# A change to a kernel

A Trainium2 kernel in raw Bass. Each change is traced through the code before it is run; then its result is given, and at the end why.

## The inputs

From the reference program:

~~~python
kernel_name = 'mk_seq_postln_d4_jaxref_r8_66d21c'
~~~

The reference program's inputs, by name, type and shape:

~~~text
L0_attn_tokens: float32 [8, 256, 128]
L0_attn_norm_w: float32 [128]
L0_attn_a: float32 [16, 64, 64]
L0_attn_b: float32 [16, 8, 64]
L0_attn_c: float32 [16, 64, 8]
L0_attn_skip: float32 [16, 8]
L0_attn_w_out: float32 [128, 128]
L0_attn_b_out: float32 [128]
L0_ffn_router_w: float32 [8, 128]
L0_ffn_w1: float32 [8, 128, 256]
L0_ffn_w2: float32 [8, 256, 128]
L1_attn_latent_queries: float32 [1, 64, 16, 8]
L1_attn_W_k: float32 [128, 128]
L1_attn_W_v: float32 [128, 128]
L1_attn_W_g: float32 [1024, 128]
L1_attn_W_p: float32 [128, 128]
L1_ffn_gate_w: float32 [64, 128]
L1_ffn_gate_bias: float32 [64]
L1_ffn_eg_w: float32 [64, 64, 128]
L1_ffn_eu_w: float32 [64, 64, 128]
L1_ffn_ed_w: float32 [64, 128, 64]
L1_ffn_sg_w: float32 [128, 128]
L1_ffn_su_w: float32 [128, 128]
L1_ffn_sd_w: float32 [128, 128]
L2_attn_Wq: float32 [128, 128]
L2_attn_Wk: float32 [128, 128]
L2_attn_Wv: float32 [128, 256]
L2_attn_Wg: float32 [128, 256]
L2_attn_Wgk: float32 [128, 4]
L2_attn_bgk: float32 [4]
L2_attn_Wo: float32 [256, 128]
L2_attn_gnorm_w: float32 [64]
L2_ffn_router_w: float32 [160, 128]
L2_ffn_expert_bias: float32 [160]
L2_ffn_w_gate: float32 [160, 64, 128]
L2_ffn_w_down: float32 [160, 128, 64]
L2_ffn_w_gate_shared: float32 [64, 128]
L2_ffn_w_down_shared: float32 [128, 64]
L3_attn_ln1_w: float32 [6, 128]
L3_attn_ln1_b: float32 [6, 128]
L3_attn_wq: float32 [6, 128, 128]
L3_attn_wk: float32 [6, 128, 128]
L3_attn_wv: float32 [6, 128, 128]
L3_attn_wo: float32 [6, 128, 128]
L3_attn_bo: float32 [6, 128]
L3_attn_ln2_w: float32 [6, 128]
L3_attn_ln2_b: float32 [6, 128]
L3_attn_w1: float32 [6, 128, 512]
L3_attn_w2: float32 [6, 512, 128]
L3_ffn_router_prob: float32 [4, 256, 4]
L3_ffn_norm_w: float32 [128]
L3_ffn_norm_b: float32 [128]
L3_ffn_q_w: float32 [128, 128]
L3_ffn_q_b: float32 [128]
L3_ffn_k_w: float32 [128, 128]
L3_ffn_k_b: float32 [128]
L3_ffn_v_w: float32 [128, 128]
L3_ffn_v_b: float32 [128]
L3_ffn_o_w: float32 [128, 128]
L3_ffn_o_b: float32 [128]
~~~

## The kernel

This version passes the check below. Parts that the changes do not touch are left out, as marked.

~~~python
from contextlib import ExitStack
import numpy as np
import concourse.bass as bass
from concourse import mybir
STAGES = '01234567'
F32 = mybir.dt.float32
BF16 = mybir.dt.bfloat16
F16 = mybir.dt.float16
ALU = mybir.AluOpType
ACT = mybir.ActivationFunctionType
AX = mybir.AxisListType
B, T, C = 8, 256, 128
# ... lines 13 to 44 left out
def layernorm_phase(nc, S, src, dst, eps=LN_EPS, gain=None, shift=None, out=None, sync=None, pool=None, ready=None):
# ... lines 46 to 51 left out
    with (nc.sbuf_tensor(f"ln_stat{S.sems.n}", [P, NT, 6], F32) as stats,
# ... lines 53 to 61 left out
        def _(pe):
# ... lines 63 to 67 left out
            if out is None:
# ... lines 69 to 74 left out
        def _(dve):
# ... lines 76 to 93 left out
            def normalise(g):
                for i in range(4 * g, 4 * g + 4):
                    last = nc.vector.tensor_scalar(rows[:, i, :], ps[:, g, i % 4 * C:(i % 4 + 1) * C], mv[:, i, 0:1],
                                                   rstd[:, i:i + 1], ALU.subtract, ALU.mult)
# ... lines 98 to 106 left out
            if out is None:
                for g in range(G + 1):
# ... lines 109 to 112 left out
                    if g > 0:
                        cut = slice((g - 1) * QW, g * QW)
                        dve.wait_ge(high_s, g)
                        nc.vector.tensor_tensor(S.x_lo[:, cut], dst[:, cut], S.x_hi[:, cut], ALU.subtract)
        @block.scalar
        def _(act):
# ... lines 119 to 128 left out
            if ready is not None:
                act.wait_ge(*ready)
            if out is None:
                for g in range(G):
                    act.wait_ge(back, g + 1)
                    q = dst[:, g * QW:(g + 1) * QW]
                    if gain is None:
# ... lines 136 to 139 left out
        def _(engine):
            if pool is not None:
                pool(engine)
        @block.sync
        def _(sp):
            if sync is not None:
                sync(sp)
            if out is not None:
# ... lines 148 to 152 left out
def l0_attn(nc, S, A):
# ... lines 154 to 158 left out
    with ExitStack() as ctx:
# ... lines 160 to 243 left out
        def _(pool):
# ... lines 245 to 247 left out
            nc.gpsimd.tensor_tensor(b_s[32:64], b_w[32:64], b_s[32:64], ALU.subtract).then_inc(b_s_done, 1)
# ... lines 249 to 252 left out
            nc.gpsimd.tensor_tensor(c_lo, c_w[:], c_hi, ALU.subtract).then_inc(c_done, 1)
# ... lines 254 to 368 left out
        def _(dve):
# ... lines 370 to 384 left out
            def xn_low(g):
                dve.wait_ge(xn_s, g + 1)
                nc.vector.tensor_tensor(by_parity(xn_lo, g), by_time(xnT, g), by_parity(xn_hi, g), ALU.subtract)\
# ... lines 388 to 392 left out
            nc.vector.tensor_tensor(at_lo, a_t[:], at_hi, ALU.subtract).then_inc(atlo_s, 1)
# ... lines 394 to 400 left out
            for t in range(T):
                for g in range(2):
                    dve.wait_ge(full_done[g], t + 1)
                    cut = slice(g * W, (g + 1) * W)
                    nc.vector.tensor_tensor(s_lo[:, t % (2 * K), cut], s_full[:, g, t % 2, :],
                                            s_hi[:, t % (2 * K), cut], ALU.subtract).then_inc(lo_done[g], 1)
# ... lines 407 to 416 left out
class Router:
    def __init__(self, nc, S, ctx, tag, E, EX, rows, w_router, top_k, score, weigh, bias=None, groups=None):
        def sb(name, shape, dt=F32):
            return ctx.enter_context(nc.sbuf_tensor(f"{tag}_{name}", shape, dt))
        self.nc, self.S, self.E, self.EX, self.rows, self.w_router, self.top_k = nc, S, E, EX, rows, w_router, top_k
# ... lines 422 to 441 left out
    def sync(self, sp):
        sp.dma_start(self.wr[:], self.w_router).then_inc(self.got, 16)
        if self.bias is not None:
            sp.dma_start(self.bias_sb[:], self.bias).then_inc(self.got, 16)
    def tensor(self, pe, seed):
        nc, ps, E = self.nc, self.S.psum, self.E
        pe.wait_ge(self.got, 16 if self.bias is None else 32)
# ... lines 449 to 496 left out
    def vector(self, dve):
# ... lines 498 to 516 left out
        def scores(h):
            half = self.halves[h]
            wide = self.bias_sb[:].unsqueeze(1).broadcast_to([P, NT // 2, E])
            if self.bias is not None:
# ... lines 521 to 543 left out
        def weights(h):
# ... lines 545 to 548 left out
            if self.weigh == "softmax":
                choose(h, sc, E, top_k, TAKEN, self.replaced)
                nc.vector.tensor_tensor(chosen, self.replaced[:, half, 0:E], values, ALU.not_equal)
                nc.vector.tensor_tensor(raw[:, half, :], values, self.top[:, half, 0:1].broadcast_to([P, NT // 2, E]),
                                        ALU.subtract).then_inc(self.biased, 1)
# ... lines 554 to 557 left out
            else:
                choose(h, sc, E, top_k, 0.0, self.replaced)
                nc.vector.tensor_tensor(chosen, values, self.replaced[:, half, 0:E], ALU.subtract)
# ... lines 561 to 575 left out
def experts_phase(nc, S, ctx, tag, weights, halves, func, gated, UB, route):
# ... lines 577 to 620 left out
    with nc.Block(no_gpsimd_drain=True) as block:
# ... lines 622 to 641 left out
        def _(pool):
            if halves:
                nc.gpsimd.memset(comb[:, 0, :], 1.0).then_inc(comb_got[0], 16)
            def low(at, k):
                pool.wait_ge(hi_done, at(k // NQ, NQ, k % NQ + 1))
                nc.gpsimd.tensor_tensor(hw_lo[:, k % HB, :], weighted(k), hw_hi[:, k % HB, :], ALU.subtract)\
                    .then_inc(lo_pool, 1)
            def body(at, turn, first):
                for s in range(UB):
# ... lines 651 to 656 left out
                    nc.gpsimd.tensor_tensor(w_lo[:, s, :], stage[:, s, :], w_hi[:, s, :], ALU.subtract)\
# ... lines 658 to 665 left out
        def _(pe):
            route.tensor(pe, open_sums)
            def product(out, cols, s, n):
                cut = slice(n * QW, (n + 1) * QW)
                for a, b in ((w_hi, x_hi), (w_hi, x_lo), (w_lo, x_hi)):
                    last = nc.tensor.matmul(out, a[:, s, cols], b[:, cut], start=(a is w_hi and b is x_hi),
                                            stop=(a is w_lo))
# ... lines 673 to 725 left out
        def _(dve):
            route.vector(dve)
            def low(at, k):
                dve.wait_ge(hi_done, at(k // NQ, NQ, k % NQ + 1))
                nc.vector.tensor_tensor(hw_lo[:, k % HB, :], weighted(k), hw_hi[:, k % HB, :], ALU.subtract)\
# ... lines 731 to 774 left out
def wait(eng, sem, j, k, unroll=2):
    if not isinstance(j, int):
        eng.wait_ge(sem, j * unroll + k)
    elif k > 0:
        eng.wait_ge(sem, k)
def split_on(dve, sem, count, hi, lo, full):
    nc = dve.bass
    nc.vector.tensor_copy(hi, full).then_inc(sem, 1)
    dve.wait_ge(sem, count)
    return nc.vector.tensor_tensor(lo, full, hi, ALU.subtract)
# ... lines 785 to 789 left out
def l1_attn(nc, S, A):
# ... lines 791 to 797 left out
    with (nc.sbuf_tensor("la_w", [P, WN], F32) as w,
# ... lines 799 to 817 left out
        with (nc.sbuf_tensor("la_kc", [P, 2, 512], F32) as kc,
# ... lines 819 to 852 left out
            def _(dve):
# ... lines 854 to 877 left out
                for b in range(B):
                    dve.wait_ge(v_high, b + 1)
                    for n in range(NCH):
                        r = slice(n * L, (n + 1) * L)
                        last = nc.vector.tensor_tensor(v_lo[r, b, :, n, 0:2 * D],
                                                       ps[r, 4 + b % 4, 0:P].rearrange("p (c d) -> p c d", c=NP),
                                                       v_hi[r, b, :, n, 0:2 * D], ALU.subtract)
# ... lines 885 to 887 left out
        with (nc.sbuf_tensor("lb_mx", [P, 2, NP * NCH], F32) as mx,
# ... lines 889 to 942 left out
            def _(dve):
                def step(j, k):
                    if live(j, k, B):
# ... lines 946 to 951 left out
                        nc.vector.tensor_tensor(z[:, q, :].rearrange("p (c n) -> p c n", n=L), s4,
                                                mx[:, q, :].unsqueeze(2).broadcast_to([P, NP * NCH, L]), ALU.subtract)\
                            .then_inc(sub_s, 1)
                    if live(j, k - 1, B):
                        q = (k - 1) % 2
                        wait(dve, t_hi, j, k)
                        nc.vector.tensor_tensor(pt_lo[:, q, :], turned, pt_hi[:, q, :], ALU.subtract).then_inc(t_lo, 1)
                    if live(j, k - 2, B):
# ... lines 960 to 977 left out
                        nc.vector.tensor_tensor(lo, o[:, :, 1, :], hi, ALU.subtract).then_inc(at_s, 1)
# ... lines 979 to 984 left out
        with (nc.sbuf_tensor("lc_mx", [P, 2, H], F32) as mx,
# ... lines 986 to 1040 left out
            def _(dve):
                def step(j, k):
                    if live(j, k, NT):
# ... lines 1044 to 1049 left out
                        nc.vector.tensor_tensor(z[:, q, :].rearrange("p (c n) -> p c n", n=L), g3,
                                                mx[:, q, :].unsqueeze(2).broadcast_to([P, H, L]), ALU.subtract)\
                            .then_inc(sub_s, 1)
                    if live(j, k - 1, NT):
                        q = (k - 1) % 2
                        wait(dve, t_hi, j, k)
                        nc.vector.tensor_tensor(et_lo[:, q, :], turned, et_hi[:, q, :], ALU.subtract).then_inc(t_lo, 1)
# ... lines 1057 to 1085 left out
def l2_attn(nc, S, A):
    H, DK, DV = 4, 32, 64
    HV = H * DV
    TB = T // P
# ... lines 1090 to 1092 left out
    with ExitStack() as ctx:
# ... lines 1094 to 1117 left out
        with (nc.sbuf_tensor("lg_w", [P, WN], F32) as w,
# ... lines 1119 to 1185 left out
            def _(dve):
# ... lines 1187 to 1191 left out
                for n in range(NQ):
                    cut = slice(n * QW, (n + 1) * QW)
                    dve.wait_ge(qk_hi, n + 1)
                    for h in range(H):
                        r = slice(h * DK, (h + 1) * DK)
                        nc.vector.tensor_tensor(q_lo[r, h, cut], ps[r, n, :], q_hi[r, h, cut], ALU.subtract)
                    nc.vector.tensor_tensor(k_lo[:, cut], ps[:, 4 + n, :], k_hi[:, cut], ALU.subtract).then_inc(qk_lo, 1)
                for i in range(NT):
# ... lines 1200 to 1202 left out
                    nc.vector.tensor_tensor(v_lo[:, i, :], ps[:, a, 0:HV], v_hi[:, i, :], ALU.subtract).then_inc(v_done, 1)
# ... lines 1204 to 1210 left out
                nc.vector.tensor_tensor(z[:], z[:], lg[:], ALU.subtract).then_inc(log_s, 1)
# ... lines 1212 to 1222 left out
        with (nc.sbuf_tensor("lh_dec", [P, 2, PAIRS], F32) as dec,
# ... lines 1224 to 1282 left out
            def _(dve):
                def step(j, k):
                    if live(j, k, B * H):
# ... lines 1286 to 1288 left out
                        for a, (lo, hi) in enumerate(((0, T), (T, PAIRS))):
                            mine = G[:, a, bass.ds(seq, 1), h:h + 1].rearrange("p b h -> p (b h)")
                            last = nc.vector.tensor_scalar(dec[:, k % 2, lo:hi], ps[:, k % 2, lo:hi], mine, 0.0,
                                                           ALU.subtract, ALU.min)
# ... lines 1293 to 1300 left out
                    if live(j, k - 2, B * H):
                        wait(dve, hi_s, j, k - 1, U)
                        nc.vector.tensor_tensor(at_lo[:, (k - 2) % 4, :], at[:, k % 2, :], at_hi[:, (k - 2) % 4, :],
                                                ALU.subtract).then_inc(lo_s, 1)
# ... lines 1305 to 1315 left out
        with (nc.sbuf_tensor("li_sd", [P, NT, H], F32) as sd,
# ... lines 1317 to 1327 left out
            def _(dve):
# ... lines 1329 to 1336 left out
                for n in range(NQ):
                    dve.wait_ge(t_hi, n + 1)
                    nc.vector.tensor_tensor(on_lo[:, n], ps[:, 2 * (n % 2):2 * (n % 2) + 2, :], on_hi[:, n],
                                            ALU.subtract).then_inc(t_lo, 1)
# ... lines 1341 to 1362 left out
def l3_attn(nc, S, A):
    DEPTH = A["lj_w"].shape[0]
    H, DH, FF = 8, 16, 4
# ... lines 1366 to 1371 left out
    with ExitStack() as ctx:
# ... lines 1373 to 1381 left out
        q, qm, qs, qr = sb("lj_q", [P, NT * H, DH]), sb("lj_qm", [P, NT * H]), sb("lj_qs", [P, NT * H]), sb("lj_qr", [P, NT * H])
# ... lines 1383 to 1441 left out
        def _(pool):
            def split(layer, n):
# ... lines 1444 to 1450 left out
                nc.gpsimd.tensor_tensor(w_lo[:, layer % 2, run], w[:, layer % 2, run], w_hi[:, layer % 2, run],
                                        ALU.subtract).then_inc(w_split, 1)
            for n in range(3):
                split(0, n)
            for g, layer, step in turns():
                at = norm_at(layer, step, "lo")
                if at and 0 <= at[1] - at[0] < DEPTH:
# ... lines 1458 to 1461 left out
                    nc.gpsimd.tensor_tensor(x_lo[:, cut(g)], y[:, cut(g)], x_hi[:, cut(g)], ALU.subtract)\
# ... lines 1463 to 1465 left out
                if g == 0 and step == STEP["mixlo"]:
                    pool.wait_ge(mix_high, layer + 1)
                    nc.gpsimd.tensor_tensor(mix_lo[:], mix[:], mix_hi[:], ALU.subtract).then_inc(mix_low, 1)
                if step == STEP["qmul"]:
                    run = cut(g, HG)
                    pool.wait_ge(q_rec, nth(layer, g))
                    nc.gpsimd.tensor_tensor(q[:, run, :], q[:, run, :], qr[:, run].unsqueeze(2).broadcast_to([P, HG, DH]),
# ... lines 1473 to 1577 left out
        def _(act):
            nc.scalar.preload_act_table_set("natural_log_exp_and_others")
# ... lines 1580 to 1638 left out
        def _(dve):
            dve.wait_ge(got, 32)
            for g, layer, step in turns():
# ... lines 1642 to 1658 left out
                if layer < DEPTH and step == STEP["bnm"]:
                    dve.wait_ge(in_rstd[1], nth(layer + 1, g))
                    for i in range(4 * g, 4 * g + 4):
                        last = nc.vector.tensor_scalar(rows[:, cut(i, C)], top[:, i % 4 * C:(i % 4 + 1) * C], mv[:, i, 0:1],
                                                       rstd[:, i:i + 1], ALU.subtract, ALU.mult)
# ... lines 1664 to 1670 left out
                if step == STEP["qsub"]:
                    heads, run = low.rearrange("p (g d) -> p g d", d=DH), cut(g, HG)
# ... lines 1673 to 1675 left out
                    nc.vector.tensor_tensor(q[:, run, :], heads, qm[:, run].unsqueeze(2).broadcast_to([P, HG, DH]),
                                            ALU.subtract).then_inc(q_sub, 1)
                if step == STEP["qsum"]:
                    run = cut(g, HG)
                    dve.wait_ge(q_exp, nth(layer, g))
                    nc.vector.tensor_reduce(qs[:, run], q[:, run, :], AX.X, ALU.add).then_inc(q_sum, 1)
                    dve.wait_ge(q_sum, nth(layer, g))
                    nc.vector.reciprocal(qr[:, run], qs[:, run]).then_inc(q_rec, 1)
                if step == STEP["own"]:
                    dve.wait_ge(k_exp, nth(layer, g))
                    nc.vector.reciprocal(k_rec[:, pair], k_sum[:, pair]).then_inc(k_recs, 1)
                    dve.wait_ge(c_up, nth(layer, g))
                    nc.vector.tensor_tensor(c[:, cut(g, 2 * P)].rearrange("p (b d) -> p b d", b=2),
                                            top[:, 0:2 * P].rearrange("p (b d) -> p b d", b=2),
                                            own[:].unsqueeze(1).broadcast_to([P, 2, P]), ALU.mult).then_inc(c_on, 1)
                if step == STEP["cw"]:
                    dve.wait_ge(k_recs, nth(layer, g))
                    dve.wait_ge(w_up, nth(layer, g))
                    nc.vector.tensor_tensor(cw[:, cut(g, 2 * P)].rearrange("p (b d) -> p b d", b=2),
                                            top[:, 2 * P:4 * P].rearrange("p (b d) -> p b d", b=2),
                                            k_rec[:, pair].unsqueeze(2).broadcast_to([P, 2, P]), ALU.mult).then_inc(w_on, 1)
                if step == STEP["xa"]:
                    dve.wait_ge(y_up, nth(layer, g))
                    nc.vector.scalar_tensor_tensor(out=xT[:, cut(g)], in0=low, scalar=cols[:, layer, 2:3],
                                                   in1=(xT if layer else x0)[:, cut(g)], op0=ALU.add, op1=ALU.add)\
                        .then_inc(x_att, 1)
                for k in range(FF):
                    if step == STEP[f"l{k}"]:
                        dve.wait_ge(h_high[k], nth(layer, g))
                        nc.vector.scalar_tensor_tensor(out=h_lo[:, g, k, :], in0=low, scalar=0.0, in1=h_hi[:, g, k, :],
                                                       op0=ALU.max, op1=ALU.subtract).then_inc(h_low[k], 1)
                if step == STEP["xf"]:
                    dve.wait_ge(down, nth(layer, g))
                    if layer == DEPTH - 1:
                        dve.wait_ge(x_both, nth(0, g))
                    nc.vector.scalar_tensor_tensor(out=xT[:, cut(g)], in0=top, scalar=1.0 - SLOPE,
                                                   in1=(x0 if layer == DEPTH - 1 else xT)[:, cut(g)],
                                                   op0=ALU.mult, op1=ALU.add).then_inc(x_ffn, 1)
def l3_ffn(nc, S, A):
    H, DH, E = 8, 16, 4
    HG, QT = H // 4, T // E
    TB = T // P
    W32 = 32
    SC = C ** -0.5
    ps = S.psum
    WT = (2 * HG + 1) * E + 5
    WN = WT * P
    QUADS = B * HG
    PAIRS = 2 * QUADS
    with ExitStack() as ctx:
        def sb(name, shape, dt=F32):
            return ctx.enter_context(nc.sbuf_tensor(name, shape, dt))
        w = sb("lq_w", [P, WN])
        w_hi, w_lo = sb("lq_whi", [P, WN], F16), sb("lq_wlo", [P, WN], F16)
        cols, v_b, sel = sb("lq_cols", [P, 2 + 2 * HG + E]), sb("lq_vb", [P, P]), sb("lq_sel", [P, P])
        ones = sb("lq_ones", [P, P], BF16)
        x2 = sb("lq_x2", [P, N])
        q_hi, q_lo, k_hi, k_lo = (sb(f"lq_{n}", [P, 2, HG, 2 * T], F16) for n in ("qhi", "qlo", "khi", "klo"))
        v = sb("lq_v", [P, 2, 2 * TB, H, W32])
        neg = sb("lq_neg", [P, 2, 4, TB])
        neg_parts = sb("lq_negparts", [P, 2, TB, 4, W32], BF16)
        neg_rows = sb("lq_negrows", [P, 2, T], BF16)
        e = sb("lq_e", [P, 4, 2, TB, T])
        u_sb = sb("lq_u", [P, 2, HG, T])
        logs, rec, o = sb("lq_logs", [P, HG * T]), sb("lq_rec", [P, HG * T]), sb("lq_o", [P, HG * T])
        o_hi, o_lo = sb("lq_ohi", [P, HG * T], F16), sb("lq_olo", [P, HG * T], F16)
        cols_got, w_got, rest_got, w_hi_s, w_lo_s = S.sems.new("lq_cols_got", "lq_w_got", "lq_rest_got", "lq_w_hi", "lq_w_lo")
        def load(sp):
            sp.dma_start(cols[:], A["lq_cols"]).then_inc(cols_got, 16)
            sp.dma_start(w[:], A["lq_w"]).then_inc(w_got, 16)
            sp.dma_start(v_b[:], A["lq_vb"]).then_inc(rest_got, 16)
            sp.dma_start(sel[:], A["lq_sel"]).then_inc(rest_got, 16)
            sp.wait_ge(rest_got, 32)
        def split(pool):
            nc.gpsimd.memset(v[:], 0.0)
            nc.gpsimd.memset(ones[:], 1.0)
            nc.gpsimd.memset(neg_parts[:], 0.0)
            pool.wait_ge(cols_got, 16)
            for n in range(E):
                c = 2 + 2 * HG + n
                quarter = [t[:].rearrange("p (b n t) -> p n b t", b=B, n=E)[:, n] for t in (x2, S.xT)]
                nc.gpsimd.tensor_scalar(quarter[0], quarter[1], 2.0, cols[:, c:c + 1], ALU.mult, ALU.add)
            pool.wait_ge(w_got, 16)
            nc.gpsimd.tensor_copy(w_hi[:], w[:]).then_inc(w_hi_s, 1)
            pool.wait_ge(w_hi_s, 1)
            nc.gpsimd.tensor_tensor(w_lo[:], w[:], w_hi[:], ALU.subtract).then_inc(w_lo_s, 1)
            nc.gpsimd.memset(v[:, :, :, :, DH:DH + 1], 1.0)
            pool.wait_ge(w_lo_s, 1)
        layernorm_phase(nc, S, S.xT, S.rT, gain=cols[:, 0:1], shift=cols[:, 1:2], sync=load, pool=split, ready=(cols_got, 16))
        def weight(n):
            return w_hi[:, n * P:(n + 1) * P], w_lo[:, n * P:(n + 1) * P]
        q_up, k_up, v_up, q_hi_s, k_hi_s, q_lo_s, k_lo_s, v_s, s_up, max_s, neg_hi_s, neg_s, neg_up, neg_on, t_up, exp_s = \
            S.sems.new(*(f"lq_{n}" for n in (
                "q_up", "k_up", "v_up", "q_hi", "k_hi", "q_lo", "k_lo", "v_on", "s_up", "max", "neg_hi", "neg", "neg_up",
                "neg_on", "t_up", "exp")))
        u_up, u_on, sums_up, logs_s, rec_s, o_s, o_hi_s, o_lo_s, y_up, y_on = S.sems.new(*(f"lq_{n}" for n in (
            "u_up", "u_on", "sums_up", "logs", "rec", "o", "o_hi", "o_lo", "y_up", "y_on")))
        block = ctx.enter_context(nc.Block(no_gpsimd_drain=True))
        STEPS = PAIRS + 12
        FILLS = {1: ("q", 0), 2: ("k", 0), 3: ("q", 1), 5: ("k", 1), 6: ("v", 0), 7: ("v", 1)}
        FIRST_BANK = {1: 4, 2: 5, 3: 6, 5: 7, 6: 2, 7: 3}
        def wait(eng, sem, count):
            if count > 0:
                eng.wait_ge(sem, count)
        def fills(s):
            if s == -1:
                return [(0, kind, n, FIRST_BANK[at]) for at, (kind, n) in FILLS.items()]
            m = s // 8 + 1
            if s >= 0 and s % 8 in FILLS and m < B // 2:
                return [(m, *FILLS[s % 8], 6)]
            return []
        def pair(p):
            return p if 0 <= p < PAIRS else None
        def quad(s, lag):
            n = (s - lag) // 2
            return n if (s - lag) % 2 == 0 and 0 <= n < QUADS else None
        def batch(s, lag):
            b = (s - lag) // 4
            return b if (s - lag) % 4 == 0 and 0 <= b < B else None
        def heads(p):
            b, a, r = p // 4, p % 4 // 2, p % 2 * 2
            return b, a, [slice(W32 * n, W32 * n + W32) for n in (r, r + 1)]
        def by_quarter(t):
            return t.rearrange("p (b n t) -> p n b t", b=2, n=E)
        @block.tensor
        def _(pe):
            free = {6: (None, 0), 7: (None, 0)}
            def claim(bank, sem, count):
                if bank in free:
                    before, seen = free[bank]
                    if before is not None:
                        pe.wait_ge(before, seen)
                    free[bank] = (sem, count)
            def project(m, kind, n, bank):
                x = [t[:, m * 2 * T:(m + 1) * 2 * T] for t in (S.x_hi, S.x_lo)]
                if kind == "v":
                    claim(bank, v_s, 2 * m + n + 1)
                    for i in range(TB):
                        at = (2 * HG * E + 2 * i) * P
                        last = products(nc, ps[:, bank, i * T:(i + 1) * T],
                                        [t[:, n * T + i * P:n * T + (i + 1) * P] for t in x],
                                        (w_hi[:, at:at + 2 * P], w_lo[:, at:at + 2 * P]))
                    last.then_inc(v_up, 1)
                else:
                    claim(bank, q_lo_s if kind == "q" else k_lo_s, 2 * m + n + 1)
                    for i in range(E):
                        last = products(nc, by_quarter(ps[:, bank, :])[:, i], weight(((kind == "k") * E + i) * HG + n),
                                        [by_quarter(t)[:, i] for t in x])
                    last.then_inc(q_up if kind == "q" else k_up, 1)
            def score_rounds(p):
                b, a, rows = heads(p)
                m, t0 = b // 2 % 2, b % 2 * T
                bank = p % 2 * 2
                out = []
                for i in range(TB):
                    for left, right in ((q_hi, k_hi), (q_hi, k_lo), (q_lo, k_hi)):
                        out.append([(ps[:, bank + j, i * T:(i + 1) * T], left[r, m, a, t0 + i * P:t0 + (i + 1) * P],
                                     right[r, m, a, t0:t0 + T], left is q_hi and right is k_hi, left is q_lo)
                                    for j, r in enumerate(rows)])
                return out
            def turned_rounds(p):
                b, a, rows = heads(p)
                m, t0 = b // 2 % 2, b % 2 * T
                out = []
                for c in range(TB):
                    for left, right in ((k_hi, q_hi), (k_hi, q_lo), (k_lo, q_hi)):
                        out.append([(ps[:, 4 + j, c * T:(c + 1) * T], left[r, m, a, t0 + c * P:t0 + (c + 1) * P],
                                     right[r, m, a, t0:t0 + T], left is k_hi and right is q_hi, False)
                                    for j, r in enumerate(rows)])
                    out.append([(ps[:, 4 + j, c * T:(c + 1) * T], ones[r.start:r.start + 2, :],
                                 neg_rows[r.start:r.start + 2, p // 2 % 2, :], False, True) for j, r in enumerate(rows)])
                return out
            for s in range(-1, STEPS):
                score, turn = pair(s), pair(s - 3)
                scores, turneds = [], []
                if score is not None:
                    b, a, _ = heads(score)
                    if score % 2 == 0 and b % 2 == 0:
                        pe.wait_ge(q_lo_s, 2 * (b // 2) + a + 1)
                        pe.wait_ge(k_lo_s, 2 * (b // 2) + a + 1)
                    if score == 1:
                        pe.wait_ge(v_s, 2)
                    wait(pe, max_s, score - 1)
                    scores = score_rounds(score)
                if turn is not None:
                    pe.wait_ge(neg_on, turn // 2 + 1)
                    wait(pe, exp_s, turn)
                    turneds = turned_rounds(turn)
                for n in range(max(len(scores), len(turneds))):
                    for out, left, right, first, last in (scores[n] if n < len(scores) else []):
                        s_last = nc.tensor.matmul(out, left, right, start=first, stop=last)
                    for out, left, right, first, last in (turneds[n] if n < len(turneds) else []):
                        t_last = nc.tensor.matmul(out, left, right, start=first, stop=last)
                    if scores and n == len(scores) - 1:
                        s_last.then_inc(s_up, 1)
                    if turneds and n == len(turneds) - 1:
                        t_last.then_inc(t_up, 1)
                if (b := batch(s, 8)) is not None:
                    pe.wait_ge(u_on, 2 * b + 2)
                    claim(6, logs_s, b + 1)
                    nc.tensor.matmul(ps[:, 6, :], sel[:], u_sb[:, b % 2].rearrange("p a t -> p (a t)"), start=True, stop=True)\
                        .then_inc(sums_up, 1)
                if (n := quad(s, 2)) is not None:
                    pe.wait_ge(neg_s, n + 1)
                    for i in range(TB):
                        last = nc.tensor.transpose(ps[:, 2, :].bitcast(BF16)[:, i * P:(i + 1) * P],
                                                   neg_parts[:, n % 2, i].rearrange("p r n -> p (r n)"), S.identb[:])
                    last.then_inc(neg_up, 1)
                if (n := quad(s, 5)) is not None:
                    b, a = n // HG, n % HG
                    pe.wait_ge(exp_s, 2 * n + 2)
                    pe.wait_ge(v_s, b + 1)
                    claim(7, u_on, n + 1)
                    for c in range(TB):
                        for r in range(4):
                            last = nc.tensor.matmul(ps[W32 * r:W32 * (r + 1), 7, 0:T], v[:, b // 2 % 2, b % 2 * TB + c, 4 * a + r, :],
                                                    e[:, (2 * n + r // 2) % 4, r % 2, c, :], start=(c == 0), stop=(c == TB - 1))
                    last.then_inc(u_up, 1)
                for m, kind, n, bank in fills(s):
                    project(m, kind, n, bank)
                if (b := batch(s, 10)) is not None:
                    pe.wait_ge(o_lo_s, b + 1)
                    claim(7, y_on, b + 1)
                    at = (2 * HG + 1) * E
                    for n in range(E):
                        for a in range(HG if n == 0 else 1):
                            cut = slice(a * T + n * QT, a * T + (n + 1) * QT)
                            last = products(nc, ps[:, 7, T + n * QT:T + (n + 1) * QT], weight(at), (o_hi[:, cut], o_lo[:, cut]),
                                            first=(a == 0), last=(n > 0 or a == HG - 1))
                            at += 1
# ... lines 1906 to 1911 stand in the diff
                    wait(act, u_up, p // 2 - 1)
                    nc.scalar.activation(e[:, p % 4].rearrange("p h c t -> p (h c t)"),
                                         ps[:, 4:6, :].rearrange("p h t -> p (h t)"), ACT.Exp, scale=SC).then_inc(exp_s, 1)
                if (n := quad(s, 2)) is not None:
                    act.wait_ge(neg_up, n + 1)
                    nc.scalar.activation(neg_rows[:, n % 2, :], ps[:, 2, :].bitcast(BF16)[:, 0:T], ACT.Copy).then_inc(neg_on, 1)
                if (n := quad(s, 5)) is not None:
                    act.wait_ge(u_up, n + 1)
                    wait(act, o_s, n // HG - 1)
                    nc.scalar.activation(u_sb[:, n // HG % 2, n % HG], ps[:, 7, 0:T], ACT.Copy).then_inc(u_on, 1)
                if (b := batch(s, 8)) is not None:
                    act.wait_ge(sums_up, b + 1)
                    nc.scalar.activation(logs[:], ps[:, 6, :], ACT.Ln).then_inc(logs_s, 1)
                    act.wait_ge(logs_s, b + 1)
                    wait(act, o_s, b)
                    nc.scalar.activation(rec[:], logs[:], ACT.Exp, scale=-1.0).then_inc(rec_s, 1)
                if (b := batch(s, 9)) is not None:
                    act.wait_ge(o_s, b + 1)
                    wait(act, y_up, b)
                    nc.scalar.activation(o_hi[:], o[:], ACT.Copy).then_inc(o_hi_s, 1)
                for m, kind, n, bank in fills(s):
                    if kind == "q":
                        act.wait_ge(q_up, 2 * m + n + 1)
                        c = 2 + n
                        nc.scalar.activation(q_hi[:, m % 2, n], ps[:, bank, :], ACT.Identity, bias=cols[:, c:c + 1])\
                            .then_inc(q_hi_s, 1)
                    if kind == "k":
                        act.wait_ge(k_up, 2 * m + n + 1)
                        c = 2 + HG + n
                        nc.scalar.activation(k_hi[:, m % 2, n], ps[:, bank, :], ACT.Identity, bias=cols[:, c:c + 1])\
                            .then_inc(k_hi_s, 1)
# ... lines 1943 to 1956 stand in the diff
                    nc.gpsimd.tensor_tensor(o[:], u_sb[:, b % 2].rearrange("p a t -> p (a t)"), rec[:], ALU.mult).then_inc(o_s, 1)
                if (b := batch(s, 9)) is not None:
                    pool.wait_ge(o_hi_s, b + 1)
                    nc.gpsimd.tensor_tensor(o_lo[:], o[:], o_hi[:], ALU.subtract).then_inc(o_lo_s, 1)
        @block.vector
        def _(dve):
            for s in range(-1, STEPS):
# ... lines 1964 to 1973 stand in the diff
                        c = 2 + n
                        nc.vector.scalar_tensor_tensor(out=q_lo[:, m % 2, n], in0=ps[:, bank, :], scalar=cols[:, c:c + 1],
                                                       in1=q_hi[:, m % 2, n], op0=ALU.add, op1=ALU.subtract).then_inc(q_lo_s, 1)
                    elif kind == "k":
                        dve.wait_ge(k_hi_s, 2 * m + n + 1)
                        c = 2 + HG + n
                        nc.vector.scalar_tensor_tensor(out=k_lo[:, m % 2, n], in0=ps[:, bank, :], scalar=cols[:, c:c + 1],
                                                       in1=k_hi[:, m % 2, n], op0=ALU.add, op1=ALU.subtract).then_inc(k_lo_s, 1)
                    else:
                        dve.wait_ge(v_up, 2 * m + n + 1)
                        for half in range(2):
                            r = slice(half * QT, (half + 1) * QT)
                            src = ps[r, bank, :].rearrange("p (i m) -> p i m", i=TB)[:, :, half * P:(half + 1) * P]
                            last = nc.vector.tensor_tensor(
                                v[r, m % 2, n * TB:(n + 1) * TB, :, 0:DH], src.rearrange("p i (h d) -> p i h d", d=DH),
                                v_b[r].rearrange("p (h d) -> p h d", d=DH).unsqueeze(1).broadcast_to([QT, TB, H, DH]), ALU.add)
                        last.then_inc(v_s, 1)
                if (b := batch(s, 10)) is not None:
                    cut = slice(b * T, (b + 1) * T)
                    dve.wait_ge(y_up, b + 1)
                    nc.vector.tensor_tensor(S.rT[:, cut], ps[:, 7, T:2 * T], x2[:, cut], ALU.add).then_inc(y_on, 1)
def build(nc, A, out):
    S = State()
    S.sems = Sems(nc)
    S.eps = [1e-5, 1e-4, 1.0]
    with (nc.psum_tensor("ps", [P, 8, 512], F32) as ps,
          nc.sbuf_tensor("xT", [P, N], F32) as xT,
          nc.sbuf_tensor("rT", [P, N], F32) as rT,
          nc.sbuf_tensor("x_hi", [P, N], F16) as x_hi,
          nc.sbuf_tensor("x_lo", [P, N], F16) as x_lo,
          nc.sbuf_tensor("ident", [P, P], F32) as ident,
          nc.sbuf_tensor("identb", [P, P], BF16) as identb,
          nc.sbuf_tensor("epsilons", [P, 3], F32) as epsilons):
        S.psum, S.xT, S.rT, S.ident, S.identb, S.epsilons = ps, xT, rT, ident, identb, epsilons
        S.x_hi, S.x_lo = x_hi, x_lo
        S.eps_ap = lambda e: epsilons[:, S.eps.index(e):S.eps.index(e) + 1]
        S.one = S.eps_ap(1.0)
        stages = [l0_attn, l0_ffn, l1_attn, l1_ffn, l2_attn, l2_ffn, l3_attn, l3_ffn]
        for k in STAGES:
            stages[int(k)](nc, S, A)
            if k not in "56":
                layernorm_phase(nc, S, rT, xT, out=out if k == STAGES[-1] else None)
            if k != STAGES[-1]:
                S.sems.give_back()
def layout(I):
    bf16 = mybir.dt.np(BF16)
    L = {}
    f = np.float32
    L["c_ident"] = np.eye(P, dtype=f)
    L["c_identb"] = np.eye(P, dtype=bf16)
    tokens = I["L0_attn_tokens"].reshape(B, 4, 2, 16, 2, C)
    L["L0_attn_rows"] = tokens.transpose(1, 4, 2, 3, 0, 5).reshape(NT, P, C)
    a = np.zeros((2, 64, 8, 2, 64), f)
    b = np.zeros((4, 8, 8, 2, 64), f)
    c = np.zeros((2, 64, 8, 16, 8), f)
    for h in range(16):
        a[h % 2, :, h // 2, h % 2, :] = I["L0_attn_a"][h]
        b[h % 4, :, h // 2, h % 2, :] = I["L0_attn_b"][h]
        c[h % 2, :, h // 2, h, :] = I["L0_attn_c"][h]
    L["L0_attn_a"] = a.reshape(P, 8, P)
    L["L0_attn_b"] = np.concatenate(3 * [b.reshape(32, 8, P)])
    L["L0_attn_c"] = c.reshape(P, 8, P)
    L["L0_attn_w_out"] = I["L0_attn_w_out"].T
    L["L0_attn_cols"] = np.stack([I["L0_attn_norm_w"], I["L0_attn_skip"].reshape(-1), I["L0_attn_b_out"]], axis=1)
    w1 = I["L0_ffn_w1"].reshape(8, P, 2, P).transpose(0, 2, 1, 3).reshape(16, P, P)
    w2 = I["L0_ffn_w2"].reshape(16, P, P)
    L["m0_w"] = np.concatenate([w1, w2], axis=2)
    L["m0_router"] = I["L0_ffn_router_w"].T
    def ups(w):
        return w.reshape(-1, 2, 64, P).transpose(0, 3, 2, 1).reshape(-1, P, P)
    def downs(w):
        return w.reshape(-1, 2, P, 64).transpose(0, 3, 1, 2).reshape(-1, P, P)
    eg = np.concatenate([I["L1_ffn_sg_w"], I["L1_ffn_eg_w"].reshape(-1, P)])
    eu = np.concatenate([I["L1_ffn_su_w"], I["L1_ffn_eu_w"].reshape(-1, P)])
    sd = I["L1_ffn_sd_w"].reshape(P, 2, 64).transpose(1, 0, 2)
    ed = np.concatenate([sd, I["L1_ffn_ed_w"]])
    L["m1_w"] = np.concatenate([ups(eg), ups(eu), downs(ed)], axis=2)
    L["m1_router"] = I["L1_ffn_gate_w"].T
    L["m1_bias"] = np.repeat(I["L1_ffn_gate_bias"][None], P, axis=0)
    z = np.zeros((64, P), f)
# ... lines 2054 to 2123 left out
    I = {k: np.asarray(v) for k, v in inputs.items()}
# ... lines 2125 to 2137 left out
~~~

## The check

Each version is built for the chip and then run in the instruction-level simulator with its race detector on. The run must end, and the outputs must be finite and agree with the reference within bounds. A version can fail by a data race, a semaphore race, a deadlock, NaN or inf, wrong values, a read of memory that it has not written, or a refusal by the build. The simulator fills memory that was never written with NaN and refuses most reads of bytes that still belong to an earlier tile. The race detector takes semaphore waits and drains, with what follows from them, as order. Queue order serves between TensorE's matmuls and transposes, except in the row-tile case below; on another engine it does not order a compute instruction's write after an earlier compute instruction's read, whatever the distance. It also counts as data races, when nothing orders them, two engines on one PSUM bank and 32-partition quadrant, reads included; two matmuls from different row tiles of one tiling mode into one bank and quadrant; and two Pool instructions in which different Q7 cores both read or both write the same 16 partitions, the cores being counted from each operand's start partition. A wait on an engine's compute instruction covers its earlier compute instructions. Most reads of SBUF or PSUM bytes last written under another tensor's name are refused, padding included.

## Change 1, to the kernel above

~~~diff
--- before.py
+++ after.py
@@ -1906,6 +1906,7 @@
                     last.then_inc(y_up, 1)
         @block.scalar
         def _(act):
+            nc.scalar.preload_act_table_set("natural_log_exp_and_others")
             for s in range(-1, STEPS):
                 if (p := pair(s - 3)) is not None:
                     act.wait_ge(t_up, p + 1)
@@ -1943,14 +1944,6 @@
         @block.gpsimd
         def _(pool):
             for s in range(-1, STEPS):
-                if (n := quad(s, 2)) is not None:
-                    pool.wait_ge(max_s, 2 * n + 2)
-                    wait(pool, neg_up, n - 1)
-                    full = neg[:, n % 2].rearrange("p r i -> p i r")
-                    nc.gpsimd.tensor_copy(neg_parts[:, n % 2, :, :, 0], full).then_inc(neg_hi_s, 1)
-                    pool.wait_ge(neg_hi_s, n + 1)
-                    nc.gpsimd.tensor_tensor(neg_parts[:, n % 2, :, :, 1], full, neg_parts[:, n % 2, :, :, 0], ALU.subtract)\
-                        .then_inc(neg_s, 1)
                 if (b := batch(s, 8)) is not None:
                     pool.wait_ge(rec_s, b + 1)
                     wait(pool, o_hi_s, b)
@@ -1964,10 +1957,18 @@
                 if (p := pair(s)) is not None:
                     bank = p % 2 * 2
                     dve.wait_ge(s_up, p + 1)
-                    wait(dve, neg_s, p // 2 - 1)
                     nc.vector.tensor_reduce(neg[:, p // 2 % 2, bank:bank + 2].rearrange("p h i -> p (h i)"),
                                             ps[:, bank:bank + 2, :].rearrange("p h (i n) -> p (h i) n", i=TB), AX.X, ALU.max,
                                             negate=True).then_inc(max_s, 1)
+                    if p % 2:
+                        n = p // 2
+                        full = neg[:, n % 2].rearrange("p r i -> p i r")
+                        dve.wait_ge(max_s, p + 1)
+                        wait(dve, neg_up, n - 1)
+                        nc.vector.tensor_copy(neg_parts[:, n % 2, :, :, 0], full).then_inc(neg_hi_s, 1)
+                        dve.wait_ge(neg_hi_s, n + 1)
+                        nc.vector.tensor_tensor(neg_parts[:, n % 2, :, :, 1], full, neg_parts[:, n % 2, :, :, 0], ALU.subtract)\
+                            .then_inc(neg_s, 1)
                 for m, kind, n, bank in fills(s):
                     if kind == "q":
                         dve.wait_ge(q_hi_s, 2 * m + n + 1)
~~~

### Trace

1. The hunks.
- Hunk 1: ScalarE in `l3_ffn` gains `preload_act_table_set("natural_log_exp_and_others")` before its loop. No buffer, no semaphore.
- Hunk 2: the Pool block under `quad(s, 2)` goes. It read `neg`, wrote columns 0 and 1 of `neg_parts[:, n % 2]`, waited on `max_s`, `neg_up`, `neg_hi_s`, and incremented `neg_hi_s`, `neg_s`.
- Hunk 3: VectorE loses `wait(dve, neg_s, p // 2 - 1)` before the reduce into `neg`, and gains the copy and the subtract for odd `p`, with `n = p // 2`.

2. Constants. `HG` = 2, `TB` = 2, `QUADS` = 16, `PAIRS` = 32, `STEPS` = 44. `neg` is [P, 2, 4, 2] fp32 and `neg_parts` is [P, 2, 2, 4, 32] bf16. The reduce of pair p writes `neg[:, p // 2 % 2, bank:bank + 2]`: p = 0 slot 0 rows 0:2, p = 1 slot 0 rows 2:4, p = 2 and 3 slot 1, p = 4 slot 0 rows 0:2 again.

3. Hunk 1. Is the set right for the block? The functions used are Exp, Ln, Copy and Identity. The Trainium skill, ScalarE: Activation LUTs, states that this set holds exp and ln, and that copy and identity are in every set. The call names no operand, so it has no data neighbour to race with. The same builder call stands in `l3_attn`, so the name exists.

4. Operands of the new instructions. `full` and `neg_parts` are SBUF, all 128 partitions from partition 0, so both inputs of the subtract start in quadrant 0. Shapes: `full` is [P, 2, 4] after `p r i -> p i r`; `neg_parts[:, n % 2, :, :, 0]` is [P, 2, 4]. Column 1 starts 2 bytes in, a multiple of the bf16 size. Columns 2 to 31 come from `memset(neg_parts[:], 0.0)` under the same name. Nothing here points to a refusal.

5. Waits that leave with the Pool block, and their successors. `pool.wait_ge(max_s, 2 * n + 2)` becomes `dve.wait_ge(max_s, p + 1)`; with p = 2n + 1 both equal 2n + 2: 2 for p = 1, 32 for p = 31. This covers both reduces of the slot before the copy reads it. `wait(pool, neg_up, n - 1)` and the `neg_hi_s` wait at `n + 1` carry over unchanged. Odd p from 1 to 31 gives n = 0 to 15, so `neg_s` still reaches 16, each semaphore with a single incrementing engine.

6. Did later Pool instructions lean on the removed waits? The multiply into `o` waits on `rec_s` at b + 1 and `o_hi_s` at b. It must also follow the previous subtract into `o_lo`, which read `o`. PE waits `pe.wait_ge(o_lo_s, b + 1)` at step 4b + 10, the `sums_up` matmul of b + 1 comes at step 4b + 12, and `rec_s` follows from it through ScalarE. That chain never used the removed block.

7. Overwrite of `neg_parts`. The copy of quad n overwrites slot n % 2, read by the transposes of quad n - 2, whose end brings `neg_up` to n - 1. For n = 2 the wait is 1, for n = 15 it is 14. The line `wait(dve, neg_up, n - 1)` closes it, and since those transposes waited on `neg_s` at n - 1, the older subtract is covered as well.

8. Deadlock? `quad(s, 2)` gives n at s = 2n + 2. PE at step 2 waits for `neg_s` ≥ 1, which VectorE now gives at its step 1, needing `s_up` ≥ 2 from PE step 1. VectorE at step 2n + 1 waits for transposes of PE step 2n - 2. Every wait points to an earlier step; no cycle.

9. The removed `wait(dve, neg_s, p // 2 - 1)`. The reduce of p overwrites the `neg` slot that the copy and subtract of quad p // 2 - 2 read. Those readers now sit on the same VectorE queue, and the check does not accept queue order for a write after a read there. Is there another chain? First case: p = 4 writes slot 0, read by the subtract of n = 0 (`neg_s` = 1).
- On VectorE between them: step 3 waits `max_s` ≥ 4, which covers the reduce of p = 3 and, by the check's rule, the earlier instructions of that engine, the subtract of n = 0 (step 1) among them. It also waits `neg_hi_s` ≥ 2, the copy of n = 1, issued after that subtract.
- Through PE: at step 2 `pe.wait_ge(neg_s, n + 1)` takes `neg_s` ≥ 1; the scores of p = 4 come later on PE, and `dve.wait_ge(s_up, p + 1)` waits for 5.
Both chains put the reduce of p = 4 after the subtract. For p = 5 the same holds a step later. Middle: p = 16 against n = 6; PE waits `neg_s` ≥ 7 at step 14, scores at step 16. Last: p = 30 and 31 against n = 13; PE waits for 14 at step 28. The removed wait is implied.

10. Neighbours in `neg`. The subtract of n = 0 reads slot 0; the next instruction of interest, the reduce of p = 2, writes slot 1. Per partition slot 0 is bytes 0 to 31 and slot 1 bytes 32 to 63, disjoint. The fills touch `q_lo`, `k_lo`, `v`, none of them shared with the new pair.

11. PSUM bank 2, where orders once passed through Pool. The transposes of quad n write bank 2 at PE step 2n + 2. Pair parity: bank = p % 2 * 2, so even p uses banks 0 and 1, odd p banks 2 and 3. The last reader of bank 2 is the reduce of p = 2n + 1. `neg_s` ≥ n + 1 follows `dve.wait_ge(max_s, p + 1)`, so the transposes follow that reduce as before. The next writer is the scores of p = 2n + 3 at step 2n + 3, after ScalarE's copy into `neg_rows`: turn = 2n, and `pe.wait_ge(neg_on, turn // 2 + 1)` is n + 1, placed before the matmuls. The reduce of p = 2n + 3 follows `s_up`. At n = 15 no further scores exist.

12. Semaphore race on `max_s`: VectorE alone increments it, and at step p it waits for its own count p + 1, with no later reduce yet issued. PE's `wait(pe, max_s, score - 1)` is untouched. One increment meets each wait.

13. The memset of `neg_parts` on Pool against the first VectorE write. `pool.wait_ge(w_lo_s, 1)` covers Pool's earlier instructions, and the subtract into `w_lo` precedes PE's projections across the block end. The end of the block in `layernorm_phase` is left out. The memset of `v`, issued beside it, already meets VectorE writes across the same boundary, so the new write needs no order that boundary did not already have to give.

14. Values. The high part is an fp32 to bf16 cast and the low part is the remainder, so a different rounding on VectorE moves into column 1. The sum is a shift inside the exponent that the later division by the sums removes. No finite error follows.

15. Weighing. No step found a fault. The riskiest access is the reduce overwriting `neg` slot p // 2 % 2 without its old wait; `dve.wait_ge(max_s, p + 1)` at the odd step before, and `pe.wait_ge(neg_s, n + 1)` with `dve.wait_ge(s_up, p + 1)`, close it. The remaining risk is the unseen block boundary of step 13. The version should pass.

Verdict before the run: it passes the check (chance of passing: 88 in 100).

### Result

The version failed with a data race.

~~~text
RaceCondition: Single-core race (core 0)
READ(lq_v) without proper synchronization with prior op WRITE(lq_v) which is Pool instruction #450, but this READ is only synchronized with Pool instructions through #449.
Prior Instruction I-23612 :  PL Memset out=[dt.float32@lq_v_set+16:[[2048, 128], [32, 64]]] mode=Const constant=1065353216 
Current Instruction I-23885 :  PE Matmult wait:S[lq_k_lo_347]>=2 out=[dt.float32@ps_set+3584:[[4096, 32], [1, 256]]] in=[dt.float32@lq_e_set:[[4096, 128], [1, 256]], dt.float32@lq_v_set:[[2048, 128], [1, 32]]] start_tensor_calc=True stop_tensor_calc=False tile_size=(128, 32) tile_position=(0, 0) 
~~~

## Trying a fix

The prior instruction, Pool #450, is `memset(v[:, :, :, :, DH:DH + 1], 1.0)`: offset 16 is `DH`. The current one is PE's first matmul of `quad(s, 5)` at step 5, into bank 7 (3584 = 7 * 512), reading `v`. The memset carries no increment; `pool.wait_ge(w_lo_s, 1)` covers only the subtract before it, consistent with #449. Formerly Pool's `neg_s` increment came after the memset, and PE's `pe.wait_ge(neg_s, n + 1)` at step 2 covered it. Deleting the Pool block moved `neg_s` to VectorE and removed that cover; Pool's first increment, `o_s`, comes only in the step 8 block. Step 13 looked at the zero memset and missed this one. A repair must put the ones under a waited increment. Issuing them before the `w_lo` subtract does so without a new semaphore; `pool.wait_ge(w_hi_s, 1)` still orders them after the zero memset.

~~~diff
--- before.py
+++ after.py
@@ -1759,6 +1759,6 @@
             nc.gpsimd.tensor_copy(w_hi[:], w[:]).then_inc(w_hi_s, 1)
             pool.wait_ge(w_hi_s, 1)
+            nc.gpsimd.memset(v[:, :, :, :, DH:DH + 1], 1.0)
             nc.gpsimd.tensor_tensor(w_lo[:], w[:], w_hi[:], ALU.subtract).then_inc(w_lo_s, 1)
-            nc.gpsimd.memset(v[:, :, :, :, DH:DH + 1], 1.0)
             pool.wait_ge(w_lo_s, 1)
         layernorm_phase(nc, S, S.xT, S.rT, gain=cols[:, 0:1], shift=cols[:, 1:2], sync=load, pool=split, ready=(cols_got, 16))
~~~

The ones memset now precedes the instruction that increments `w_lo_s`, so Pool's existing wait covers it before the block ends, and the boundary likely carries that order to PE, as the message's "through #449" suggests. No count or space changes. The memset of `ones` and the zero memsets of `v` and `neg_parts` were already covered, and the chains for `o`, `o_lo` and `rec` do not need the removed Pool block. A second fault behind the first remains possible, but none shows in the printed lines. Chance of passing: 92 in 100.

The patched version passed the check.

The pass confirms that the uncovered ones memset was the only fault the check met; the version was not run on a chip. The patch cures it: the write now lies under `w_lo_s`, which Pool already awaits. The `w_lo` subtract and its increment now come behind the memset. A new semaphore on the memset, awaited by PE before the `quad(s, 5)` matmuls, would serve too. The "must" of the try is too strong, since the check takes drains as order as well as waits. That the block boundary carries the order to PE rests on left-out lines, as the forecast's "likely" says.

## Why change 1 failed

The check decides it: a wait on an engine's compute instruction covers that instruction and the engine's earlier compute instructions, not a later one, even if the later one is issued before the wait.

The Trainium skill, Trainium Architecture — The Big Picture, says engines synchronize only through semaphores, so the order is missing on a chip too. Whether harm would follow there is not settled.

The trace in hindsight. Step 13 stopped short. Its "`pool.wait_ge(w_lo_s, 1)` covers Pool's earlier instructions" holds for Pool's instructions up to the subtract, not for all that stand before the wait. Its "The memset of `v`, issued beside it, already meets VectorE writes across the same boundary" is true of the 0.0 memset alone. VectorE writes only `0:DH` of `v`, so it never meets column `DH`; the reader of that column is PE.

Steps 5 and 6 listed the waits Pool lost and asked only "Did later Pool instructions lean on the removed waits?". Step 11 asked what became of the orders that once passed through Pool, but for PSUM bank 2 alone. No step asked which of Pool's own earlier writes PE lost once `neg_s` stopped being a Pool increment. The printed code pointed to it, though the lines of the block boundary are left out: among PE's waits in this block, the first on a Pool increment is `o_lo_s` at s = 10, after the read at s = 5.

Step 15 called the boundary a remaining risk, but for the wrong access, and its "The version should pass" was false. Step 8's "Every wait points to an earlier step" is too wide, since `dve.wait_ge(s_up, p + 1)` waits for PE's scores of the same step. There is still no cycle, because PE's `neg_s` wait at step 2n + 2 needs VectorE only through step 2n + 1, and so PE only up to that step. The chains of steps 7 and 9, on `neg_parts` and `neg`, hold.

To carry over. When an increment moves from one engine to another, list the old engine's earlier reads and writes that the increment covered, including those in a previous block. For each, check that every conflicting access on another engine is still ordered after it, directly or through other engines, by a wait on that instruction or a later compute instruction of the old engine, or by a drain of the old engine and a wait or barrier that follows it.
